# A change to a kernel

A Trainium2 kernel in Tile for eight cores. Each change is traced through the code before it is run; then its result is given, and at the end why.

## The inputs

From the reference program:

~~~python
kernel_name = 'mk_prb_d1_jaxref_r8_d39e0a'
~~~

The reference program's inputs, by name, type and shape, before any split over the cores:

~~~text
L0_attn_x: bfloat16 [4, 1024, 128]
L0_attn_w_qkv: bfloat16 [384, 128]
L0_attn_w_proj: bfloat16 [128, 128]
L0_attn_b_proj: bfloat16 [128]
L0_attn_rpe_q_table: bfloat16 [16, 8, 63]
L0_attn_rpe_k_table: bfloat16 [16, 8, 63]
L0_attn_rpe_v_table: bfloat16 [16, 63, 8]
L0_ffn_gate_w: bfloat16 [64, 128]
L0_ffn_gate_b: bfloat16 [64]
L0_ffn_w1: bfloat16 [64, 88, 128]
L0_ffn_w2: bfloat16 [64, 128, 88]
L0_ffn_w3: bfloat16 [64, 88, 128]
L0_ffn_ws1: bfloat16 [176, 128]
L0_ffn_ws2: bfloat16 [128, 176]
L0_ffn_ws3: bfloat16 [176, 128]
~~~

## The kernel

This version passes the check below. Parts that the changes do not touch are left out, as marked.

~~~python
import numpy as np
import concourse.bass as bass
import concourse.tile as tile
from concourse import mybir
BF = mybir.dt.bfloat16
F32 = mybir.dt.float32
I32 = mybir.dt.int32
U32 = mybir.dt.uint32
ACTF = mybir.ActivationFunctionType
ALU = mybir.AluOpType
AX = mybir.AxisListType
SCALE = 8 ** -0.5
EPS = 1e-5
GROUPS = [list(range(8))]
SAFE = 70.0 ** 2 / 3.0
def input_shard_spec():
    eight = ("core_a", "core_b", "hbm")
    return {
        "L0_ffn_w1": (eight, None, None),
        "L0_ffn_w2": (eight, None, None),
        "L0_ffn_w3": (eight, None, None),
    }
def units_of_bank(b):
    if b == 0:
        return [(J, J, 1, 128 * J, 0) for J in range(4)]
    if b == 1:
        return [(J, J - 1, 1, 128 * (J - 1), 0) for J in range(1, 5)]
    if b == 2:
        return [(0, 1, 1, 0, 1), (1, 2, 1, 128, 1), (2, 3, 1, 256, 1), (0, 3, 1, 384, 1)]
    if b == 3:
        return [(0, 2, 1, 0, 1), (1, 3, 1, 128, 1), (2, 0, 1, 256, 0), (3, 1, 1, 384, 0)]
    if b == 4:
        return [(3, 0, 1, 0, 0), (4, 0, 3, 128, 0)]
    return [(b, 0, 4, 0, 0)]
VIDX = {(0, J): J for J in range(8)}
VIDX.update({(1, J): 8 + J for J in range(3)})
def kernel(tc, ins, outs):
    nc = tc.nc
    V, S, G, T, Y = nc.vector, nc.scalar, nc.gpsimd, nc.tensor, nc.sync
# ... lines 40 to 43 left out
    def mm(o, l, r, start=False):
        T.matmul(o, lhsT=l, rhs=r, start=start, stop=True, skip_group_check=True)
    def view(t, offset, dims):
        a = t[:]
        return bass.AP(a.tensor, offset, [list(a.ap[0])] + [list(d) for d in dims])
    def flat(t):
        return t[:].rearrange("p a b -> p (a b)")
    with (
# ... lines 52 to 57 left out
        tc.tile_pool(name="dram", bufs=1, space=bass.MemoryType.DRAM) as D,
    ):
        def bank(shape=(128, 512), name="bk"):
            return PM.tile(list(shape), F32, name=name, tag="m")
        xt = C.tile([128, 8, 128], BF, name="xt")
        Y.dma_start(out=xt[:, 0:4], in_=x[bass.ds(pid * 512, 512), :].rearrange("(p t) c -> p t c", t=4))
        S.dma_start(out=xt[:, 4:8], in_=x[bass.ds((pid // 2) * 1024 + (1 - half) * 512, 512), :].rearrange("(p t) c -> p t c", t=4))
        wqkv = C.tile([128, 3, 128], BF, name="wqkv")
        Y.dma_start(out=wqkv[:], in_=ins["L0_attn_w_qkv"][:, :].rearrange("(a p) c -> p a c", p=128))
        rk_in = C.tile([128, 63], BF, name="rk_in")
        S.dma_start(out=rk_in[:], in_=ins["L0_attn_rpe_k_table"][:, :, :].rearrange("h d m -> (h d) m"))
        rq_in = C.tile([128, 63], BF, name="rq_in")
        Y.dma_start(out=rq_in[:], in_=ins["L0_attn_rpe_q_table"][:, :, :].rearrange("h d m -> (h d) m"))
        rv_ap = ins["L0_attn_rpe_v_table"][:, :, :]
        rvn = C.tile([1, 2, 128], BF, name="rvn")
        for j in range(2):
            Y.dma_start(out=rvn[:, j].rearrange("p (h d) -> p h d", d=8), in_=rv_ap[:, 62 * j, :][None])
        rv_in = C.tile([16, 63, 8], BF, name="rv_in")
        Y.dma_start(out=rv_in[:], in_=rv_ap)
        gw_in = C.tile([64, 128], BF, name="gw_in")
        Y.dma_start(out=gw_in[:], in_=ins["L0_ffn_gate_w"][:, :])
        gb = C.tile([128, 64], BF, name="gb")
        Y.dma_start(out=gb[:], in_=ins["L0_ffn_gate_b"][None, :].to_broadcast([128, 64]))
        wp_in = C.tile([128, 128], BF, name="wp_in")
        bp_in = C.tile([1, 128], BF, name="bp_in")
        ws1_in = C.tile([88, 2, 128], BF, name="ws1_in")
        ws3_in = C.tile([88, 2, 128], BF, name="ws3_in")
        ws2_in = C.tile([128, 176], BF, name="ws2_in")
        w1_in = C.tile([88, 8, 128], BF, name="w1_in")
        w3_in = C.tile([88, 8, 128], BF, name="w3_in")
        w2_in = C.tile([128, 8, 88], BF, name="w2_in")
        def late_loads():
            Y.dma_start(out=wp_in[:], in_=ins["L0_attn_w_proj"][:, :])
            Y.dma_start(out=bp_in[:], in_=ins["L0_attn_b_proj"][None, :])
            Y.dma_start(out=ws1_in[:], in_=ins["L0_ffn_ws1"][:, :].rearrange("(a p) c -> p a c", p=88))
            Y.dma_start(out=ws3_in[:], in_=ins["L0_ffn_ws3"][:, :].rearrange("(a p) c -> p a c", p=88))
            Y.dma_start(out=ws2_in[:], in_=ins["L0_ffn_ws2"][:, :])
            Y.dma_start(out=w1_in[:], in_=ins["L0_ffn_w1"][:, :, :].rearrange("e i c -> i e c"))
            Y.dma_start(out=w3_in[:], in_=ins["L0_ffn_w3"][:, :, :].rearrange("e i c -> i e c"))
            Y.dma_start(out=w2_in[:], in_=ins["L0_ffn_w2"][:, :, :].rearrange("e d i -> d e i"))
        def iota(shape, pattern, base, cm, name, dt=F32):
            t_ = C.tile(shape, dt, name=name)
            G.iota(t_[:], pattern, base=base, channel_multiplier=cm, allow_small_or_imprecise_dtypes=True)
            return t_
        def zero(t, eng=None):
            a = t[:]
            if len(a.shape) == 3:
                a = a.rearrange("p a b -> p (a b)")
            elif len(a.shape) == 4:
                a = a.rearrange("p a b c -> p (a b c)")
            (eng or G).memset(a.bitcast(U32), 0)
        warm = C.tile([128, 512], BF, name="warm")
        G.memset(warm[:].bitcast(U32), 0)
        def dummies(n):
            pw = bank()
            for _ in range(n):
                mm(pw[:], warm[:, 0:128], warm[:], start=True)
# ... lines 115 to 119 left out
        rtab = C.tile([128, 5, 32], F32, name="rtab")
# ... lines 121 to 127 left out
        vvs = C.tile([128, 11, 16, 32], BF, name="vv")
# ... lines 129 to 131 left out
        tq_p = C.tile([128, 320], BF, name="tq_p")
        tk_p = C.tile([128, 288], BF, name="tk_p")
# ... lines 134 to 137 left out
        kds = [C.tile([128, 4, 34, 32], BF, name=f"kd{i}") for i in range(2)]
        qds = [C.tile([128, 4, 512], BF, name=f"qd{i}") for i in range(2)]
        zero(kds[0])
        pv = PB.tile([16, 320, 8], BF, name="pv", tag="big", bufs=1)
        G.memset(pv[:].rearrange("h u d -> h (u d)").bitcast(U32), 0)
        bts = [C.tile([128, 16, 32], BF, name=f"bt{i}") for i in range(2)]
        kA, qA, tqs, tks, tvs = {}, {}, {}, {}, {}
        arr, wA = {}, {}
        PEe, DVEe = mybir.EngineType.PE, mybir.EngineType.DVE
        with tc.manual_schedule(engines={PEe, DVEe}):
            for nm in ("k", "q"):
                arr[nm] = C.tile([128, 16, 32], BF, name="arr_" + nm, tag={"k": "sG", "q": "sH"}[nm])
                zero(arr[nm], V)
            onesr = C.tile([1, 128], BF, name="onesr")
            V.memset(onesr[:], 1.0)
            ones16 = C.tile([16, 1], BF, name="ones16")
            V.memset(ones16[:], 1.0)
            odd = C.tile([128, 2], F32, name="odd")
            V.tensor_copy(odd[:, 0:1], odd_tab[:, bass.ds(pid, 1)])
            natp = C.tile([128, 1], F32, name="natp")
# ... lines 158 to 161 left out
            pint = C.tile([128, 4], I32, name="pint")
            for j, (op_, val) in enumerate(((ALU.bitwise_and, 31), (ALU.arith_shift_right, 3), (ALU.bitwise_and, 7), (ALU.bitwise_and, 63))):
                V.tensor_scalar(pint[:, j:j + 1], iopi[:], val, None, op0=op_)
            perm = C.tile([128, 128], BF, name="perm")
            V.tensor_scalar(perm[:], iof[:], natp[:], None, op0=ALU.is_equal)
            pf = C.tile([128, 4], F32, name="pf")
            V.tensor_copy(pf[:], pint[:])
            r31, pdiv8, pmod8, pmod64 = (pf[:, j:j + 1] for j in range(4))
            ident = C.tile([128, 128], BF, name="ident")
            V.tensor_scalar(ident[:], iof[:], iop[:], None, op0=ALU.is_equal)
            hm = C.tile([128, 16], F32, name="hm")
            V.tensor_scalar(hm[:], iof[:, :16], pdiv8, None, op0=ALU.is_equal)
            V.tensor_scalar(arr["k"][:, :, 0:8], iof[:].rearrange("p (h d) -> p h d", d=8), iop[:], None, op0=ALU.is_equal)
            def rsqrt(va, n, name, fill=()):
                fill = list(fill)
                def other():
                    if fill:
                        fill.pop(0)()
                yi = C.tile([128, n], I32, name=name + "_yi")
                V.tensor_scalar(yi[:], va.bitcast(I32), 1, None, op0=ALU.logical_shift_right)
                other()
                y = C.tile([128, n], F32, name=name + "_y")
                V.tensor_scalar(y[:].bitcast(I32), yi[:], -1, 0x5F3759DF, op0=ALU.mult, op1=ALU.add)
                other()
                t_ = C.tile([128, n], F32, name=name + "_t")
# ... lines 187 to 196 left out
            def norm(src, n, name, fill=()):
                st = C.tile([128, n, 6], F32, name=name + "_st")
                mv = C.tile([128, n, 2], F32, name=name + "_mv")
                for t in range(n):
                    V.bn_stats(st[:, t], src[t])
                for t in range(n):
                    V.bn_aggr(mv[:, t], st[:, t])
                va = C.tile([128, n], F32, name=name + "_va")
                V.tensor_scalar(va[:], mv[:, :, 1], EPS, None, op0=ALU.add)
                return mv, rsqrt(va[:], n, name, fill)
            rk = C.tile([128, 63], F32, name="rk")
            rq = C.tile([128, 63], F32, name="rq")
            blend = {}
            def eff1(nm, src):
                blend[nm] = C.tile([128, 63], F32, name=nm + "_t")
                V.tensor_scalar(blend[nm][:], src[:], is_even, None, op0=ALU.mult)
            def eff2(nm, src, dst):
                V.scalar_tensor_tensor(dst[:], src[:, ::-1], is_odd, blend[nm][:], op0=ALU.mult, op1=ALU.add)
            def arow(nm, row, tab, m):
                V.tensor_scalar(arr[nm][:, :, row], hm[:], tab[:, m:m + 1], SCALE, op0=ALU.mult, op1=ALU.mult)
            oh32 = C.tile([128, 32], F32, name="oh32")
            rtmp = C.tile([128, 5, 32], F32, name="rtmp")
            rowi = C.tile([128, 5], F32, name="rowi")
            fill = [
# ... lines 221 to 223 left out
                lambda: V.tensor_scalar(oh32[:], iof[:, :32], r31, None, op0=ALU.is_equal),
                lambda: V.tensor_tensor(rtmp[:], rtab[:], oh32[:].unsqueeze(1).to_broadcast([128, 5, 32]), op=ALU.mult),
            ]
            dummies(16)
            mv, rs = norm([xt[:, t] for t in range(8)], 8, "ln", fill)
            nmr = C.tile([128, 8], F32, name="nmr")
            V.scalar_tensor_tensor(nmr[:], mv[:, :, 0], -1.0, rs[:], op0=ALU.mult, op1=ALU.mult)
            xnb = C.tile([128, 1024], BF, name="xnb", tag="sA")
            for t in (4, 5, 6):
                S.activation(xnb[:, t * 128:t * 128 + 128], xt[:, t], ACTF.Identity, scale=rs[:, t:t + 1], bias=nmr[:, t:t + 1])
            for t in (7, 0, 1, 2, 3):
                V.tensor_scalar(xnb[:, t * 128:t * 128 + 128], xt[:, t], mv[:, t, 0:1], rs[:, t:t + 1], op0=ALU.subtract, op1=ALU.mult)
            V.tensor_reduce(rowi[:], rtmp[:], axis=AX.X, op=ALU.add)
            kon, qm0, qc0, qm1, qc1 = (rowi[:, j:j + 1] for j in range(5))
            wT = C.tile([128, 3, 128], BF, name="wT")
            pT = bank((128, 4, 128))
            for i in range(3):
                mm(pT[:, i], wqkv[:, i], ident[:], start=(i == 0))
            S.copy(wT[:], pT[:, 0:3])
            dummies(8)
            pA = {}
            for nm, i in (("k", 1), ("q", 0)):
                wA[nm] = C.tile([128, 512], BF, name="wA_" + nm)
                pA[nm] = bank()
                mm(pA[nm][:], wqkv[:, i], flat(arr[nm]), start=True)
                S.copy(wA[nm][:, 0:128], pA[nm][:, 0:128])
                V.tensor_copy(wA[nm][:, 128:512], pA[nm][:, 128:512])
            xnT = C.tile([128, 1024], BF, name="xnT")
# ... lines 252 to 257 left out
            def project(g, *halves):
                if halves[0]:
                    kA[g] = PB.tile([128, 1024], BF, name="kA", bufs=2)
                    qA[g] = PB.tile([128, 2, 512], BF, name="qA", bufs=2)
                for hf in halves:
                    p_ = bank()
                    mm(p_[:], wA["k"][:, g * 128:g * 128 + 128], xnT[:, hf * 512:hf * 512 + 512], start=True)
                    S.activation(kA[g][:, hf * 512:hf * 512 + 512], p_[:], ACTF.Identity, bias=kon)
                    if hf:
                        p_ = bank()
                        mm(p_[:], wA["q"][:, g * 128:g * 128 + 128], xnT[:, 0:512], start=True)
                        V.tensor_scalar(qA[g][:, 0], p_[:], qm0, qc0, op0=ALU.mult, op1=ALU.add)
                        V.tensor_scalar(qA[g][:, 1, 128:512], p_[:, 128:512], qm1, qc1, op0=ALU.mult, op1=ALU.add)
            project(0, 1, 0)
        k8_d = D.tile([8, 16, 544], BF, name="k8_d")
        q8_d = D.tile([8, 16, 512], BF, name="q8_d")
        k8 = C.tile([128, 1024], BF, name="k8", tag="sD")
        q8 = C.tile([128, 512], BF, name="q8", tag="sE")
        tq_d = D.tile([8, 16, 320], BF, name="tq_d")
        tk_d = D.tile([8, 16, 288], BF, name="tk_d")
        mask16 = C.tile([128, 512], BF, name="mask16")
        sel = C.tile([128, 32], BF, name="sel")
        def near_k():
            p_ = bank()
            mm(p_[:], wT[:, 1], xnT[:, 0:512], start=True)
            V.tensor_copy(k8[:, 0:512], p_[:])
            p_ = bank()
            mm(p_[:], wT[:, 1], xnT[:, 512:1024], start=True)
            S.copy(k8[:, 512:1024], p_[:])
            Y.dma_start(out=k8_d[:].rearrange("d h n -> h d n"), in_=k8[:, 0:544])
        def near_q():
            p_ = bank()
            mm(p_[:], wT[:, 0], xnT[:, 0:512], start=True)
            V.tensor_scalar(q8[:], p_[:], SCALE, None, op0=ALU.mult)
            Y.dma_start(out=q8_d[:].rearrange("d h n -> h d n"), in_=q8[:])
        def near_tables():
            V.tensor_scalar(tk_p[:, 127:188], rq[:, 1:62], rq[:, 0:1], SCALE, op0=ALU.subtract, op1=ALU.mult)
            V.tensor_scalar(tk_p[:, 188:286], rq[:, 62:63].to_broadcast([128, 98]), rq[:, 0:1], SCALE, op0=ALU.subtract, op1=ALU.mult)
            V.tensor_scalar(tk_p[:, 0:30], rq[:, 32:62], rq[:, 62:63], SCALE, op0=ALU.subtract, op1=ALU.mult)
            Y.dma_start(out=tk_d[:].rearrange("d h u -> h d u"), in_=tk_p[:])
            V.tensor_scalar(tq_p[:, 97:158], rk[:, 1:62], rk[:, 62:63], None, op0=ALU.subtract)
            V.tensor_scalar(tq_p[:, 0:97], rk[:, 0:1].to_broadcast([128, 97]), rk[:, 62:63], None, op0=ALU.subtract)
            V.tensor_scalar(tq_p[:, 287:317], rk[:, 1:31], rk[:, 0:1], None, op0=ALU.subtract)
            Y.dma_start(out=tq_d[:].rearrange("d h u -> h d u"), in_=tq_p[:])
            l15 = C.tile([128, 1], F32, name="l15")
            V.tensor_scalar(l15[:], pdiv8, -1.0, 15.0, op0=ALU.mult, op1=ALU.add)
            V.tensor_scalar(mask16[:], io16[:], l15[:], None, op0=ALU.is_equal)
            V.tensor_scalar(sel[:], iof[:, :32], pmod8, None, op0=ALU.is_equal)
        def expand(g, masks=True):
            krep = PB.tile([128, 4, 544], BF, name="krep", tag="rep", bufs=1)
            qrep = PB.tile([128, 4, 512], BF, name="qrep", tag="rep", bufs=1)
            tqs[g] = PB.tile([128, 4, 320], BF, name="tqx", bufs=2)
            tks[g] = PB.tile([128, 4, 288], BF, name="tkx", bufs=2)
            for dst, d_, n, step in ((krep, k8_d, 544, 0), (tks[g], tk_d, 288, 1), (qrep, q8_d, 512, 0), (tqs[g], tq_d, 320, 1)):
                a = d_[:]
                m = 4 * n - 16 * step
                src = bass.AP(a.tensor, a.offset + 4 * g * n, [[step, 16], [16 * n, 8], [1, m]])
                Y.dma_start(out=flat(dst)[:, 0:m], in_=src)
            kd, qd = kds[g % 2], qds[g % 2]
            V.tensor_tensor(kd[:, :, :, 0:16], krep[:].rearrange("p h (b l) -> p h b l", l=16), mask16[:, 0:16].unsqueeze(1).unsqueeze(1).to_broadcast([128, 4, 34, 16]), op=ALU.mult)
            (V if g == 0 else G).tensor_tensor(qd[:], qrep[:], mask16[:].unsqueeze(1).to_broadcast([128, 4, 512]), op=ALU.mult)
        rvt = C.tile([1, 2, 128], F32, name="rvt")
        rvrow = C.tile([1, 2, 128], BF, name="rvrow")
        def value_rows():
            V.tensor_scalar(rvt[:], rvn[:, ::-1], is_even[:1], None, op0=ALU.mult)
            V.scalar_tensor_tensor(rvrow[:], rvn[:], is_odd[:1], rvt[:], op0=ALU.mult, op1=ALU.add)
        def values(side, J0, n):
            p_ = bank((128, 4, 128))
            for k_ in range(n):
                J = J0 + k_
                mm(p_[:, k_], xnT[:, J * 128:J * 128 + 128], wT[:, 2], start=(k_ == 0))
                mm(p_[:, k_], onesr[:], rvrow[:, side])
            i = VIDX[(side, J0)]
            V.tensor_copy(vvs[:, i:i + n, :, 0:8], p_[:, 0:n].rearrange("p n (h d) -> p n h d", d=8))
        pv_d = D.tile([16, 320, 8], BF, name="pv_d")
        def value_tables():
            rv_t = C.tile([16, 63, 8], F32, name="rv_t")
            V.tensor_scalar(rv_t[:], rv_in[:], is_even[:16], None, op0=ALU.mult)
            rv = C.tile([16, 63, 8], F32, name="rv")
            V.scalar_tensor_tensor(rv[:], rv_in[:, ::-1, :], is_odd[:16], rv_t[:], op0=ALU.mult, op1=ALU.add)
            G.tensor_tensor(pv[:, 97:158], rv[:, 1:62], rv[:, 62:63].to_broadcast([16, 61, 8]), op=ALU.subtract)
            G.tensor_tensor(pv[:, 0:97], rv[:, 0:1].to_broadcast([16, 97, 8]), rv[:, 62:63].to_broadcast([16, 97, 8]), op=ALU.subtract)
            G.tensor_tensor(pv[:, 287:317], rv[:, 1:31], rv[:, 0:1].to_broadcast([16, 30, 8]), op=ALU.subtract)
            Y.dma_start(out=pv_d[:], in_=pv[:])
            for i in range(2):
                zero(bts[i])
            zero(kds[1])
        def load_tv(g):
            a = pv_d[:]
            tvs[g] = PB.tile([128, 4, 190, 8], BF, name="tvx", bufs=2)
            src = bass.AP(a.tensor, a.offset + 4 * g * 320 * 8, [[8, 128], [320 * 8, 4], [1, 190 * 8]])
            Y.dma_start(out=tvs[g][:].rearrange("p h u d -> p h (u d)"), in_=src)
        pidf = C.tile([128, 1], F32, name="pidf")
        ident32 = C.tile([128, 128], F32, name="ident32")
        upper = C.tile([128, 128], BF, name="upper")
        asel = C.tile([128, 4, 128], BF, name="asel")
        iob = C.tile([128, 512], BF, name="iob")
        def late_constants():
            V.tensor_copy(pidf[:], pid_tab[:, bass.ds(pid, 1)])
            V.tensor_scalar(ident32[:], iof[:], iop[:], None, op0=ALU.is_equal)
            V.tensor_scalar(upper[:], iof[:], iop[:], None, op0=ALU.is_ge)
            zero(asel)
            V.tensor_scalar(asel[:].rearrange("p g (h r) -> p (g h) r", r=32)[:, :, 0:8], iof[:].rearrange("p (h d) -> p h d", d=8), iop[:], None, op0=ALU.is_equal)
            G.iota(iob[:], [[1, 512]], base=-256, channel_multiplier=0, allow_small_or_imprecise_dtypes=True)
        wpP = C.tile([128, 4, 128], BF, name="wpP")
        oT = [C.tile([128, 2, 512], BF, name=f"oT{g}") for g in range(4)]
        def scores(items, ps):
            uns = [units_of_bank(b) for b, h in items]
            for n in range(4):
                for k_, (b, h) in enumerate(items):
                    if n < len(uns[k_]):
                        J, it, nit, col, side = uns[k_][n]
                        g, r = h // 4, 32 * (h % 4)
                        mm(ps[:, k_, col:col + 128 * nit], kA[g][r:r + 32, J * 128:J * 128 + 128], qA[g][r:r + 32, side, it * 128:(it + nit) * 128], start=(n == 0))
        def op(grp, n, o, l, r, start=False):
            return (grp, max(n, 60), lambda: mm(o, l, r, start=start))
# ... lines 374 to 381 left out
            def kb(grp, col, n, jb, sec, c):
                blk = view(kd, (hh * 34 + jb) * 32 + 16 * sec, [[1, 32]])
                ops.append(op(grp, n, ps[32 * grp:32 * grp + 32, col:col + n], blk, tk[:, hh, c:c + n]))
            def qb(cb, c, t0, nt):
                for grp in range(4):
                    ops.append(op(grp, 16 * nt, p4[32 * grp:32 * grp + 32, 0:nt, 16 * cb:16 * cb + 16], tq[:, hh, c + 32 * grp:c + 32 * grp + 32], qh[:, t0:t0 + nt, cb, :]))
# ... lines 388 to 407 left out
        def value_ops(b, h, pr, av, started):
            ops = []
            r = 32 * (h % 4)
            for J, it, nit, col, side in units_of_bank(b):
                ops.append(op(h % 4, 128 * nit, av[r:r + 32, it * 128:(it + nit) * 128], vvs[:, VIDX[(side, J)], h, :], pr[:, col:col + 128 * nit], start=(h not in started)))
                started.add(h)
            return ops
# ... lines 415 to 418 left out
            def part(cb, lo, t0, nt, src, first=False):
                for grp in range(4):
                    l = tvs[h // 4][:, h % 4, lo + 4 * grp:lo + 4 * grp + 4, :].rearrange("p u d -> p (u d)")
                    ops.append(op(grp, 16 * nt, t4[32 * grp:32 * grp + 32, t0:t0 + nt, 16 * cb:16 * cb + 16], l, src[:, 0:nt, 16 * cb:16 * cb + 16], start=first))
# ... lines 423 to 429 left out
        def run_ops(ops):
            queues = [[o for o in ops if o[0] == grp] for grp in range(4)]
            at, t_ = [0] * 4, [0] * 4
            while True:
                live = [grp for grp in range(4) if at[grp] < len(queues[grp])]
                if not live:
                    break
                grp = min(live, key=lambda k_: (t_[k_], k_))
                _, cost, call = queues[grp][at[grp]]
                call()
                at[grp] += 1
                t_[grp] += cost
        def finish_group(g, av):
            at = W.tile([128, 512], F32, name="at", bufs=1)
            V.transpose(at[:], av[:])
            a3 = at[:].rearrange("p (n r) -> p n r", r=32)
            rec = W.tile([128, 16], F32, name="rec", bufs=2)
            V.reciprocal(rec[:], a3[:, :, 8])
            bt = bts[g % 2]
            V.tensor_tensor(bt[:, :, 0:8], a3[:, :, 0:8], rec[:].unsqueeze(2).to_broadcast([128, 16, 8]), op=ALU.mult)
            V.transpose(oT[g][:, 0], flat(bt))
            V.tensor_copy(oT[g][:, 1], oT[g][:, 0, ::-1])
        SIZES = [3, 2]
        def attend(groups, orders, hooks):
# ... lines 454 to 459 left out
            while len(done_groups) < len(groups):
                ops = []
                fresh = []
                if pos < len(items):
# ... lines 464 to 467 left out
                    ps = PS.tile([128, big, 512], F32, name=f"s{big}", tag=f"s{big}", bufs=1)
# ... lines 469 to 475 left out
                    pr = PB.tile([128, 3, 512], BF, name="pr", bufs=8)
# ... lines 477 to 487 left out
                while ready and count < 5:
                    b, h = ready[0]
                    g = h // 4
                    if g not in avs:
                        if any(k_ not in done_groups for k_ in avs):
                            break
                        avs[g] = PAV.tile([128, 512], F32, name="av")
# ... lines 495 to 505 left out
                for h, te in masks:
                    tm = W.tile([128, 512], BF, name="tm", bufs=3)
# ... lines 508 to 513 left out
                todo.append(fresh)
                if len(todo) >= (2 if step > 3 else 9):
                    while len(todo) > 1:
                        ready += todo.pop(0)
                for f in hooks.get(step, ()):
                    f()
                step += 1
        FAR = [5, 6, 7, 4, 3, 0, 1, 2]
        STAG = [[0, 1, 2, 5, 6, 7, 3, 4], [5, 0, 1, 2, 6, 7, 3, 4], [5, 6, 7, 0, 1, 2, 3, 4], [5, 6, 7, 3, 0, 1, 2, 4]]
        orders = [[FAR] * 4, STAG, STAG, STAG]
        E = {}
        gx = C.tile([128, 512], F32, name="gx", tag="sF")
        gxb = C.tile([128, 512], BF, name="gxb")
        gwT = C.tile([128, 64], F32, name="gwT")
        cum_d = D.tile([8, 8, 512], BF, name="cum_d")
        def softmax64(pl, n, name):
            mx = C.tile([128, n], F32, name=name + "_mx")
            V.tensor_reduce(mx[:], pl, axis=AX.X, op=ALU.max)
            sc = C.tile([128, n, 64], F32, name=name + "_sc")
            V.tensor_tensor(sc[:], pl, mx[:].unsqueeze(2).to_broadcast([128, n, 64]), op=ALU.subtract)
            S.activation(sc[:], sc[:], ACTF.Exp)
            sm = C.tile([128, n], F32, name=name + "_sm")
            V.tensor_reduce(sm[:], sc[:], axis=AX.X, op=ALU.add)
            V.reciprocal(sm[:], sm[:])
            return sc, sm
        def gate1a():
            for t in range(4):
                E["xn32", t] = C.tile([128, 128], F32, name=f"xn32_{t}")
                G.tensor_scalar(E["xn32", t][:], xt[:, t], mv[:, t, 0:1], rs[:, t:t + 1], op0=ALU.subtract, op1=ALU.mult)
        def gate1b():
            p_ = bank()
            mm(p_[:, 0:64], gw_in[:], ident[:64, :64], start=True)
            V.tensor_copy(gwT[:], p_[:, 0:64])
            pg = bank((128, 4, 128))
            for t in range(4):
                mm(pg[:, t], E["xn32", t][:], ident32[:], start=(t == 0))
            V.tensor_copy(gx[:].rearrange("p (q t) -> p q t", t=4), pg[:].rearrange("p t q -> p q t"))
            G.tensor_copy(gxb[:], gx[:])
        def gate2a():
            pl = bank((128, 4, 64))
# ... lines 554 to 556 left out
            mt = C.tile([128, 4, 64], F32, name="mt")
            top = C.tile([128, 4, 8], F32, name="top")
            msel = C.tile([128, 4, 64], BF, name="msel")
# ... lines 560 to 564 left out
        def gate2b():
            msel = E["msel"]
            pc = bank((64, 4, 128))
            for t in range(4):
                mm(pc[:, t], msel[:, t], upper[:], start=(t == 0))
            cum = C.tile([64, 512], BF, name="cum", tag="sE")
            V.tensor_copy(cum[:], flat(pc))
            with tc.collective(replica_groups=GROUPS, shared_outs=[cum_d[:]], sems=1) as cc:
                (recv,) = cc.sems
                cc.remote_dma_broadcast_einops(cum_d[:], cum[:], remote_sem=recv, rearrange="R (S e) f -> S e R f")
                cc.wait_inc(recv, 16, acquire=[cum_d[:]])
        w1T = C.tile([128, 8, 88], BF, name="w1T")
        w3T = C.tile([128, 8, 88], BF, name="w3T")
        s1T = C.tile([128, 2, 88], BF, name="s1T")
        s3T = C.tile([128, 2, 88], BF, name="s3T")
        s2T = C.tile([88, 2, 128], BF, name="s2T")
        def weights_up(src, dst, e0):
            p_ = bank((128, 4, 88))
            for e in range(4):
                mm(p_[:, e], src[:, e0 + e], ident[:88, :88], start=(e == 0))
            V.tensor_copy(dst[:, e0:e0 + 4], p_[:])
        def weights_down(e0):
            if e0 == 0:
                E["w2T"] = C.tile([88, 8, 128], BF, name="w2T", tag="sA")
            w2T = E["w2T"]
            p_ = bank((88, 4, 128))
            for e in range(4):
                mm(p_[:, e], w2_in[:, e0 + e], ident[:], start=(e == 0))
            V.tensor_copy(w2T[:, e0:e0 + 4], p_[:])
        def weights_shared():
            p_ = bank((128, 4, 88))
            for a in range(2):
                mm(p_[:, a], ws1_in[:, a], ident[:88, :88], start=(a == 0))
                mm(p_[:, 2 + a], ws3_in[:, a], ident[:88, :88])
            V.tensor_copy(s1T[:], p_[:, 0:2])
            V.tensor_copy(s3T[:], p_[:, 2:4])
            p_ = bank((88, 4, 128))
            for a in range(2):
                mm(p_[:, a], ws2_in[:, a * 88:a * 88 + 88], ident[:], start=(a == 0))
            V.tensor_copy(s2T[:], p_[:, 0:2])
        def weights_out():
            wpT = C.tile([128, 128], BF, name="wpT")
            p_ = bank((128, 4, 128))
            mm(p_[:, 0], wp_in[:], ident[:], start=True)
            V.tensor_copy(wpT[:], p_[:, 0])
            E["wpT"] = wpT
        def weights_out2():
            wpT = E["wpT"]
            p_ = bank((128, 4, 128))
            for g in range(4):
                mm(p_[:, g], asel[:, g], wpT[:], start=(g == 0))
            V.tensor_copy(wpP[:], p_[:])
        def swiglu(p1, p3, name, tag=None):
            th = W.tile([88, 512], F32, name="th", bufs=1)
            S.activation(th[:], p1, ACTF.Tanh, scale=0.5)
            V.scalar_tensor_tensor(th[:], th[:], 1.0, p1, op0=ALU.add, op1=ALU.mult)
            h_ = C.tile([88, 512], BF, name=name, tag=tag or name)
            V.scalar_tensor_tensor(h_[:], th[:], 0.5, p3, op0=ALU.mult, op1=ALU.mult)
            return h_
        hs = {}
        def shared_up(a):
            p1 = bank((88, 512))
            mm(p1[:], s1T[:, a], gxb[:], start=True)
            p3 = bank((88, 512))
            mm(p3[:], s3T[:, a], gxb[:], start=True)
            hs[a] = swiglu(p1[:], p3[:], f"hs{a}", ("sG", "sH")[a])
        def shared_down():
            E["acc"] = acc = C.tile([128, 4, 128], F32, name="acc", tag="sF")
            pz = bank((128, 4, 128))
            for t in range(4):
                mm(pz[:, t], onesr[:], bp_in[:], start=(t == 0))
                for a in range(2):
                    mm(pz[:, t], hs[a][:, t::4], s2T[:, a])
            V.tensor_tensor(acc[:], pz[:], xt[:, 0:4], op=ALU.add)
        flag = C.tile([1, 1], I32, name="flag")
        m4 = C.tile([16, 5], F32, name="m4")
        def bound(part):
            if part == 0:
                E["hmb"] = C.tile([128, 16], BF, name="hmb")
                V.tensor_copy(E["hmb"][:], hm[:])
                E["sq"] = []
                for j, (src, lo_, n, sc_) in enumerate(((q8, 0, 512, 1.0), (k8, 0, 512, 1.0), (k8, 512, 512, 1.0), (rk, 0, 63, 1.0), (rq, 0, 63, SCALE))):
                    sq = C.tile([128, n], BF, name=f"sq{j}")
                    G.tensor_tensor(sq[:], src[:, lo_:lo_ + n], src[:, lo_:lo_ + n], op=ALU.mult)
                    E["sq"].append(sq)
            if part == 1:
                for j in range(5):
                    p_ = bank()
                    n = 63 if j > 2 else 512
                    mm(p_[:16, 0:n], E["hmb"][:], E["sq"][j][:], start=True)
                    V.tensor_reduce(m4[:, j:j + 1], p_[:16, 0:n], axis=AX.X, op=ALU.max)
            if part == 2:
                b_ = C.tile([16, 4], F32, name="b_")
                V.tensor_tensor(b_[:, 0:1], m4[:, 1:2], m4[:, 2:3], op=ALU.max)
                V.tensor_tensor(b_[:, 1:2], b_[:, 0:1], m4[:, 3:4], op=ALU.add)
                V.tensor_tensor(b_[:, 1:2], b_[:, 1:2], m4[:, 0:1], op=ALU.mult)
                V.scalar_tensor_tensor(b_[:, 0:1], b_[:, 0:1], SCALE * SCALE, m4[:, 4:5], op0=ALU.mult, op1=ALU.mult)
                V.tensor_tensor(b_[:, 0:1], b_[:, 0:1], b_[:, 1:2], op=ALU.add)
                okb = C.tile([16, 1], BF, name="okb")
                V.tensor_scalar(okb[:], b_[:, 0:1], SAFE, None, op0=ALU.is_le)
                p_ = bank()
                mm(p_[:1, 0:1], okb[:], ones16[:], start=True)
                V.tensor_scalar(flag[:], p_[:1, 0:1], -1.0, 16.0, op0=ALU.mult, op1=ALU.add)
        def slots1():
            crows = cum_d[:].rearrange("e r (k f) -> (e r k) f", f=128)
            E["crows"] = crows
            cr = C.tile([128, 2, 128], BF, name="cr")
            G.dma_start(out=cr[:], in_=crows.rearrange("(a p) f -> p a f", p=128))
            u32t = C.tile([128, 32], F32, name="u32t")
            G.tensor_scalar(u32t[:], iof[:, :32], r31, None, op0=ALU.is_ge)
            ei = C.tile([128, 2], I32, name="ei")
            V.tensor_scalar(ei[:, 0:1], iopi[:], 5, None, op0=ALU.arith_shift_right)
            V.tensor_scalar(ei[:, 1:2], iopi[:], 6, None, op0=ALU.arith_shift_right)
            ef = C.tile([128, 2], F32, name="ef")
            V.tensor_copy(ef[:], ei[:])
            slot_e = iota([128, 2, 128], [[2, 2], [1, 2], [0, 64]], 0, 0, "slot_e")
            esel = C.tile([128, 2, 128], BF, name="esel")
# ... lines 682 to 685 left out
        def slots2():
            cr, u32t, esel, e_of, crows = (E[k_] for k_ in ("cr", "u32t", "esel", "e_of", "crows"))
            pre = bank((128, 4, 32))
            cw = C.tile([128, 2, 32], BF, name="cw")
# ... lines 690 to 693 left out
            full_t = C.tile([128, 4, 32], F32, name="full_t")
            V.tensor_scalar(full_t[:], pre[:], pmod64, None, op0=ALU.is_le)
            ntile = C.tile([128, 4], F32, name="ntile")
            V.tensor_reduce(ntile[:], full_t[:], axis=AX.X, op=ALU.add)
            V.tensor_tensor(full_t[:], full_t[:], pre[:], op=ALU.mult)
            rank = C.tile([128, 4], F32, name="rank")
            V.tensor_reduce(rank[:], full_t[:], axis=AX.X, op=ALU.max)
            V.tensor_scalar(rank[:], rank[:], -1.0, pmod64, op0=ALU.mult, op1=ALU.add)
            rowf = C.tile([128, 4], F32, name="rowf")
            V.tensor_scalar(rowf[:], ntile[:], 31.0, None, op0=ALU.min)
            V.scalar_tensor_tensor(rowf[:], e_of[:], 32.0, rowf[:], op0=ALU.mult, op1=ALU.add)
            rowu = C.tile([128, 4], U32, name="rowu")
            V.tensor_copy(rowu[:], rowf[:])
            gr = C.tile([128, 4, 128], BF, name="gr")
# ... lines 708 to 710 left out
        def slots3():
            ntile, rank, gr = E["ntile"], E["rank"], E["gr"]
            tin_f = C.tile([128, 4], F32, name="tin_f")
            junk = C.tile([128, 128], BF, name="junk")
            for k_ in range(4):
                V.tensor_scalar(junk[:], gr[:, k_], rank[:, k_:k_ + 1], 0.0, op0=ALU.is_le, op1=ALU.add, accum_out=tin_f[:, k_:k_ + 1])
            tok = C.tile([128, 4], F32, name="tok")
            V.scalar_tensor_tensor(tok[:], ntile[:], 128.0, tin_f[:], op0=ALU.mult, op1=ALU.add)
            toku = C.tile([128, 4], U32, name="toku")
            tokc = C.tile([128, 4], F32, name="tokc")
            V.tensor_scalar(tokc[:], tok[:], 4095.0, None, op0=ALU.min)
            V.tensor_copy(toku[:], tokc[:])
            xe = C.tile([128, 4, 128], BF, name="xe")
# ... lines 724 to 726 left out
        E["ally"] = ally = PB.tile([128, 8, 528], BF, name="ally", tag="big", bufs=1)
        def expert1a():
            xe = E["xe"]
            emv, ers = norm([xe[:, k_] for k_ in range(4)], 4, "eln")
            E["xn"] = [C.tile([128, 128], BF, name=f"xne{k_}") for k_ in range(4)]
            for k_ in range(4):
                V.tensor_scalar(E["xn"][k_][:], xe[:, k_], emv[:, k_, 0:1], ers[:, k_:k_ + 1], op0=ALU.subtract, op1=ALU.mult)
        def expert1b():
            xeT = C.tile([128, 512], BF, name="xeT")
            pe = bank((128, 4, 128))
            for k_ in range(4):
                mm(pe[:, k_], E["xn"][k_][:], ident[:], start=(k_ == 0))
            V.tensor_copy(xeT[:], flat(pe))
            E["xeT"] = xeT
        def expert2():
            xeT, e_of = E["xeT"], E["e_of"]
            gwTb = C.tile([128, 64], BF, name="gwTb")
# ... lines 744 to 748 left out
            eg = C.tile([128, 4], F32, name="eg")
            V.scalar_tensor_tensor(eg[:], pidf[:].to_broadcast([128, 4]), 8.0, e_of[:], op0=ALU.mult, op1=ALU.add)
            wsl = C.tile([128, 4], F32, name="wsl")
            for k_ in range(4):
                oh = W.tile([128, 64], F32, name="oh")
# ... lines 754 to 756 left out
            E["wsl"] = wsl
        def expert3():
            xeT = E["xeT"]
            p1 = bank((88, 512))
            p3 = bank((88, 512))
            for p_, w_ in ((p1, w1T), (p3, w3T)):
                for e in range(8):
                    mm(p_[:, 64 * e:64 * e + 64], w_[:, e], xeT[:, 64 * e:64 * e + 64], start=(e == 0))
            E["he"] = swiglu(p1[:], p3[:], "he", "sC")
        def expert4():
# ... lines 767 to 771 left out
            pay = C.tile([128, 4, 132], BF, name="pay")
# ... lines 773 to 776 left out
            V.tensor_copy(pay[:, :, 129], E["tin_f"][:])
            with tc.collective(replica_groups=GROUPS, shared_outs=[ally[:]], sems=1) as cc:
                (recv,) = cc.sems
                cc.remote_dma_broadcast_einops(ally[:], flat(pay), remote_sem=recv, repeat="R p f -> S p R f")
                cc.wait_inc(recv, 16, acquire=[ally[:]])
        al4 = ally[:].rearrange("p r (k f) -> p (r k) f", f=132)
        yT = C.tile([128, 512], BF, name="yT")
        def combine1():
            rel = C.tile([128, 32], F32, name="rel")
            V.scalar_tensor_tensor(rel[:], al4[:, :, 128], 128.0, al4[:, :, 129], op0=ALU.mult, op1=ALU.add)
            offs = C.tile([128, 1], F32, name="offs")
            V.tensor_scalar(offs[:], pidf[:], -512.0, -256.0, op0=ALU.mult, op1=ALU.add)
            V.tensor_scalar(rel[:], rel[:], offs[:], None, op0=ALU.add)
            E["rel"] = rel
            E["pm"] = bank()
        def combine2(s0):
            for s_ in range(s0, s0 + 4):
                ohs = W.tile([128, 512], BF, name="ohs", bufs=4)
                V.tensor_scalar(ohs[:], iob[:], E["rel"][:, s_:s_ + 1], None, op0=ALU.is_equal)
                mm(E["pm"][:], al4[:, s_, 0:128], ohs[:], start=(s_ == 0))
        def combine3():
            V.tensor_copy(yT[:], E["pm"][:])
        lo = half * 512
        def project_out(po, gs, first):
            for g in gs:
                of = oT[g][:].rearrange("p a n -> p (a n)")
                for t in range(4):
                    mm(po[:, t], of[:, bass.ds(lo + t, 128, step=4)], wpP[:, g], start=(first and g == gs[0] and t == 0))
        def early_out():
            E["base"] = base = C.tile([128, 4, 128], F32, name="base", tag="sD")
            po = bank((128, 4, 128))
            for t in range(4):
                mm(po[:, t], yT[:, t::4], ident[:], start=(t == 0))
            project_out(po, (0, 1, 2), False)
            V.tensor_tensor(base[:], E["acc"][:], po[:], op=ALU.add)
        hooks = {
            0: [near_k, value_rows], 1: [near_q, near_tables, lambda: expand(0)], 2: [lambda: values(0, 4, 4), value_tables, lambda: load_tv(0)],
            3: [lambda: values(0, 0, 4)], 4: [lambda: values(1, 0, 3), late_loads, late_constants],
            5: [gate1a], 7: [gate1b], 8: [gate2a], 11: [gate2b], 9: [lambda: project(1, 1)], 10: [lambda: project(1, 0), lambda: expand(1)],
            12: [weights_shared, lambda: load_tv(1)], 13: [lambda: shared_up(0)], 14: [lambda: shared_up(1)], 17: [shared_down],
            15: [slots1, lambda: bound(0)], 16: [slots2, lambda: bound(1)], 18: [weights_out, lambda: bound(2)], 19: [weights_out2],
            20: [slots3, lambda: project(2, 1)], 21: [lambda: project(2, 0), lambda: expand(2)], 22: [lambda: load_tv(2), lambda: weights_up(w1_in, w1T, 0)],
            23: [lambda: weights_up(w1_in, w1T, 4)], 24: [lambda: weights_up(w3_in, w3T, 0), expert1a], 25: [lambda: weights_up(w3_in, w3T, 4)],
            26: [expert1b], 27: [lambda: weights_down(0)], 28: [expert2, lambda: weights_down(4)], 29: [expert3], 32: [expert4],
            33: [lambda: project(3, 1)], 34: [lambda: project(3, 0), lambda: expand(3)], 35: [lambda: load_tv(3)],
            38: [combine1, lambda: combine2(0)], 39: [lambda: combine2(4)], 40: [lambda: combine2(8)], 41: [lambda: combine2(12)], 42: [lambda: combine2(16)],
            43: [lambda: combine2(20)], 44: [lambda: combine2(24)], 45: [lambda: combine2(28)], 47: [combine3], 49: [early_out],
        }
        with tc.manual_schedule(engines={mybir.EngineType.PE}):
            attend([0, 1, 2, 3], orders, hooks)
        po = bank((128, 4, 128))
        project_out(po, (3,), True)
        fin = C.tile([128, 512], BF, name="fin")
        V.tensor_tensor(fin[:], flat(E["base"]), flat(po), op=ALU.add)
        every = PB.tile([128, 8, 512], BF, name="every", tag="big", bufs=1)
        with tc.collective(replica_groups=GROUPS, shared_outs=[every[:]], sems=1) as cc:
            (recv,) = cc.sems
            cc.remote_dma_broadcast_einops(every[:], fin[:], remote_sem=recv, repeat="R p f -> S p R f")
            cc.wait_inc(recv, 16, acquire=[every[:]])
        o_ap = out[:, :, :]
        dst = bass.AP(o_ap.tensor, 0, [[512, 128], [65536, 8], [1, 512]])
        Y.dma_start(out=dst, in_=every[:])
~~~

## The check

Each version is built for the chip and then run in the instruction-level simulator with its race detector on. The run must end, and the outputs must be finite and agree with the reference within bounds. A version can fail by a data race, a semaphore race, a deadlock, NaN or inf, wrong values, a read of memory that it has not written, or a refusal by the build. The simulator fills memory that was never written with NaN and refuses most reads of bytes that still belong to an earlier tile. Tile gives a tile its slot at its first write; tiles of one tag take their slots in the order in which the code first writes them, while other ready work may be reordered; a deadlock over slots is found when the kernel is built.

## Change 1, to the kernel above

~~~diff
--- before.py
+++ after.py
@@ -141,10 +141,10 @@
         pv = PB.tile([16, 320, 8], BF, name="pv", tag="big", bufs=1)
         G.memset(pv[:].rearrange("h u d -> h (u d)").bitcast(U32), 0)
         bts = [C.tile([128, 16, 32], BF, name=f"bt{i}") for i in range(2)]
-        kA, qA, tqs, tks, tvs = {}, {}, {}, {}, {}
+        kA, qA, tqs, tks, tvs, E = {}, {}, {}, {}, {}, {}
         arr, wA = {}, {}
-        PEe, DVEe = mybir.EngineType.PE, mybir.EngineType.DVE
-        with tc.manual_schedule(engines={PEe, DVEe}):
+        ORDERED = {mybir.EngineType.PE, mybir.EngineType.DVE, mybir.EngineType.Activation, mybir.EngineType.SP}
+        with tc.manual_schedule(engines=ORDERED):
             for nm in ("k", "q"):
                 arr[nm] = C.tile([128, 16, 32], BF, name="arr_" + nm, tag={"k": "sG", "q": "sH"}[nm])
                 zero(arr[nm], V)
@@ -235,11 +235,6 @@
                 V.tensor_scalar(xnb[:, t * 128:t * 128 + 128], xt[:, t], mv[:, t, 0:1], rs[:, t:t + 1], op0=ALU.subtract, op1=ALU.mult)
             V.tensor_reduce(rowi[:], rtmp[:], axis=AX.X, op=ALU.add)
             kon, qm0, qc0, qm1, qc1 = (rowi[:, j:j + 1] for j in range(5))
-            wT = C.tile([128, 3, 128], BF, name="wT")
-            pT = bank((128, 4, 128))
-            for i in range(3):
-                mm(pT[:, i], wqkv[:, i], ident[:], start=(i == 0))
-            S.copy(wT[:], pT[:, 0:3])
             dummies(8)
             pA = {}
             for nm, i in (("k", 1), ("q", 0)):
@@ -268,7 +263,15 @@
                         mm(p_[:], wA["q"][:, g * 128:g * 128 + 128], xnT[:, 0:512], start=True)
                         V.tensor_scalar(qA[g][:, 0], p_[:], qm0, qc0, op0=ALU.mult, op1=ALU.add)
                         V.tensor_scalar(qA[g][:, 1, 128:512], p_[:, 128:512], qm1, qc1, op0=ALU.mult, op1=ALU.add)
+            for t in range(4):
+                E["xn32", t] = C.tile([128, 128], F32, name=f"xn32_{t}", tag=f"sx{t}")
+                G.tensor_scalar(E["xn32", t][:], xt[:, t], mv[:, t, 0:1], rs[:, t:t + 1], op0=ALU.subtract, op1=ALU.mult)
             project(0, 1, 0)
+            wT = C.tile([128, 3, 128], BF, name="wT")
+            pT = bank((128, 4, 128))
+            for i in range(3):
+                mm(pT[:, i], wqkv[:, i], ident[:], start=(i == 0))
+            S.copy(wT[:], pT[:, 0:3])
         k8_d = D.tile([8, 16, 544], BF, name="k8_d")
         q8_d = D.tile([8, 16, 512], BF, name="q8_d")
         k8 = C.tile([128, 1024], BF, name="k8", tag="sD")
@@ -304,18 +307,22 @@
             V.tensor_scalar(mask16[:], io16[:], l15[:], None, op0=ALU.is_equal)
             V.tensor_scalar(sel[:], iof[:, :32], pmod8, None, op0=ALU.is_equal)
         def expand(g, masks=True):
-            krep = PB.tile([128, 4, 544], BF, name="krep", tag="rep", bufs=1)
-            qrep = PB.tile([128, 4, 512], BF, name="qrep", tag="rep", bufs=1)
+            krep = PB.tile([128, 4, 544], BF, name="krep", bufs=1)
+            qrep = PB.tile([128, 4, 512], BF, name="qrep", bufs=1)
             tqs[g] = PB.tile([128, 4, 320], BF, name="tqx", bufs=2)
             tks[g] = PB.tile([128, 4, 288], BF, name="tkx", bufs=2)
-            for dst, d_, n, step in ((krep, k8_d, 544, 0), (tks[g], tk_d, 288, 1), (qrep, q8_d, 512, 0), (tqs[g], tq_d, 320, 1)):
+            for dst, d_, n, step in ((krep, k8_d, 544, 0), (qrep, q8_d, 512, 0), (tks[g], tk_d, 288, 1), (tqs[g], tq_d, 320, 1)):
                 a = d_[:]
                 m = 4 * n - 16 * step
                 src = bass.AP(a.tensor, a.offset + 4 * g * n, [[step, 16], [16 * n, 8], [1, m]])
                 Y.dma_start(out=flat(dst)[:, 0:m], in_=src)
-            kd, qd = kds[g % 2], qds[g % 2]
+            E["krep", g], E["qrep", g] = krep, qrep
+        def mask_k(g):
+            kd, krep = kds[g % 2], E["krep", g]
             V.tensor_tensor(kd[:, :, :, 0:16], krep[:].rearrange("p h (b l) -> p h b l", l=16), mask16[:, 0:16].unsqueeze(1).unsqueeze(1).to_broadcast([128, 4, 34, 16]), op=ALU.mult)
-            (V if g == 0 else G).tensor_tensor(qd[:], qrep[:], mask16[:].unsqueeze(1).to_broadcast([128, 4, 512]), op=ALU.mult)
+        def mask_q(g):
+            qd, qrep = qds[g % 2], E["qrep", g]
+            V.tensor_tensor(qd[:], qrep[:], mask16[:].unsqueeze(1).to_broadcast([128, 4, 512]), op=ALU.mult)
         rvt = C.tile([1, 2, 128], F32, name="rvt")
         rvrow = C.tile([1, 2, 128], BF, name="rvrow")
         def value_rows():
@@ -521,25 +528,20 @@
         FAR = [5, 6, 7, 4, 3, 0, 1, 2]
         STAG = [[0, 1, 2, 5, 6, 7, 3, 4], [5, 0, 1, 2, 6, 7, 3, 4], [5, 6, 7, 0, 1, 2, 3, 4], [5, 6, 7, 3, 0, 1, 2, 4]]
         orders = [[FAR] * 4, STAG, STAG, STAG]
-        E = {}
         gx = C.tile([128, 512], F32, name="gx", tag="sF")
-        gxb = C.tile([128, 512], BF, name="gxb")
+        gxb = C.tile([128, 512], BF, name="gxb", tag="sK")
         gwT = C.tile([128, 64], F32, name="gwT")
         cum_d = D.tile([8, 8, 512], BF, name="cum_d")
         def softmax64(pl, n, name):
             mx = C.tile([128, n], F32, name=name + "_mx")
             V.tensor_reduce(mx[:], pl, axis=AX.X, op=ALU.max)
-            sc = C.tile([128, n, 64], F32, name=name + "_sc")
+            sc = C.tile([128, n, 64], F32, name=name + "_sc", tag="sI")
             V.tensor_tensor(sc[:], pl, mx[:].unsqueeze(2).to_broadcast([128, n, 64]), op=ALU.subtract)
             S.activation(sc[:], sc[:], ACTF.Exp)
             sm = C.tile([128, n], F32, name=name + "_sm")
             V.tensor_reduce(sm[:], sc[:], axis=AX.X, op=ALU.add)
             V.reciprocal(sm[:], sm[:])
             return sc, sm
-        def gate1a():
-            for t in range(4):
-                E["xn32", t] = C.tile([128, 128], F32, name=f"xn32_{t}")
-                G.tensor_scalar(E["xn32", t][:], xt[:, t], mv[:, t, 0:1], rs[:, t:t + 1], op0=ALU.subtract, op1=ALU.mult)
         def gate1b():
             p_ = bank()
             mm(p_[:, 0:64], gw_in[:], ident[:64, :64], start=True)
@@ -728,7 +730,7 @@
         def expert1a():
             xe = E["xe"]
             emv, ers = norm([xe[:, k_] for k_ in range(4)], 4, "eln")
-            E["xn"] = [C.tile([128, 128], BF, name=f"xne{k_}") for k_ in range(4)]
+            E["xn"] = [C.tile([128, 128], BF, name=f"xne{k_}", tag=f"sx{k_}") for k_ in range(4)]
             for k_ in range(4):
                 V.tensor_scalar(E["xn"][k_][:], xe[:, k_], emv[:, k_, 0:1], ers[:, k_:k_ + 1], op0=ALU.subtract, op1=ALU.mult)
         def expert1b():
@@ -780,7 +782,6 @@
                 cc.remote_dma_broadcast_einops(ally[:], flat(pay), remote_sem=recv, repeat="R p f -> S p R f")
                 cc.wait_inc(recv, 16, acquire=[ally[:]])
         al4 = ally[:].rearrange("p r (k f) -> p (r k) f", f=132)
-        yT = C.tile([128, 512], BF, name="yT")
         def combine1():
             rel = C.tile([128, 32], F32, name="rel")
             V.scalar_tensor_tensor(rel[:], al4[:, :, 128], 128.0, al4[:, :, 129], op0=ALU.mult, op1=ALU.add)
@@ -795,7 +796,8 @@
                 V.tensor_scalar(ohs[:], iob[:], E["rel"][:, s_:s_ + 1], None, op0=ALU.is_equal)
                 mm(E["pm"][:], al4[:, s_, 0:128], ohs[:], start=(s_ == 0))
         def combine3():
-            V.tensor_copy(yT[:], E["pm"][:])
+            E["yT"] = C.tile([128, 512], BF, name="yT", tag="sK")
+            V.tensor_copy(E["yT"][:], E["pm"][:])
         lo = half * 512
         def project_out(po, gs, first):
             for g in gs:
@@ -806,23 +808,55 @@
             E["base"] = base = C.tile([128, 4, 128], F32, name="base", tag="sD")
             po = bank((128, 4, 128))
             for t in range(4):
-                mm(po[:, t], yT[:, t::4], ident[:], start=(t == 0))
+                mm(po[:, t], E["yT"][:, t::4], ident[:], start=(t == 0))
             project_out(po, (0, 1, 2), False)
             V.tensor_tensor(base[:], E["acc"][:], po[:], op=ALU.add)
         hooks = {
-            0: [near_k, value_rows], 1: [near_q, near_tables, lambda: expand(0)], 2: [lambda: values(0, 4, 4), value_tables, lambda: load_tv(0)],
-            3: [lambda: values(0, 0, 4)], 4: [lambda: values(1, 0, 3), late_loads, late_constants],
-            5: [gate1a], 7: [gate1b], 8: [gate2a], 11: [gate2b], 9: [lambda: project(1, 1)], 10: [lambda: project(1, 0), lambda: expand(1)],
-            12: [weights_shared, lambda: load_tv(1)], 13: [lambda: shared_up(0)], 14: [lambda: shared_up(1)], 17: [shared_down],
-            15: [slots1, lambda: bound(0)], 16: [slots2, lambda: bound(1)], 18: [weights_out, lambda: bound(2)], 19: [weights_out2],
-            20: [slots3, lambda: project(2, 1)], 21: [lambda: project(2, 0), lambda: expand(2)], 22: [lambda: load_tv(2), lambda: weights_up(w1_in, w1T, 0)],
-            23: [lambda: weights_up(w1_in, w1T, 4)], 24: [lambda: weights_up(w3_in, w3T, 0), expert1a], 25: [lambda: weights_up(w3_in, w3T, 4)],
-            26: [expert1b], 27: [lambda: weights_down(0)], 28: [expert2, lambda: weights_down(4)], 29: [expert3], 32: [expert4],
-            33: [lambda: project(3, 1)], 34: [lambda: project(3, 0), lambda: expand(3)], 35: [lambda: load_tv(3)],
-            38: [combine1, lambda: combine2(0)], 39: [lambda: combine2(4)], 40: [lambda: combine2(8)], 41: [lambda: combine2(12)], 42: [lambda: combine2(16)],
-            43: [lambda: combine2(20)], 44: [lambda: combine2(24)], 45: [lambda: combine2(28)], 47: [combine3], 49: [early_out],
+            0: [near_k, value_rows],
+            1: [near_q, near_tables, lambda: expand(0)],
+            2: [lambda: values(0, 4, 4), value_tables],
+            3: [lambda: values(0, 0, 4), lambda: load_tv(0), late_constants],
+            4: [lambda: values(1, 0, 3), gate1b],
+            5: [late_loads], 8: [lambda: expand(1)],
+            6: [gate2a],
+            7: [lambda: mask_k(0), lambda: mask_q(0)],
+            9: [gate2b],
+            10: [lambda: project(1, 1), lambda: load_tv(1)],
+            11: [lambda: project(1, 0), lambda: mask_k(1), lambda: mask_q(1)], 12: [weights_shared],
+            13: [lambda: shared_up(0)],
+            14: [slots1],
+            15: [lambda: shared_up(1)],
+            16: [slots2, lambda: expand(2)],
+            17: [shared_down, lambda: bound(0)],
+            18: [lambda: load_tv(2), lambda: bound(1)],
+            20: [lambda: project(2, 1), lambda: bound(2)],
+            21: [slots3, lambda: project(2, 0)],
+            22: [lambda: mask_k(2), lambda: weights_up(w1_in, w1T, 0)],
+            23: [lambda: mask_q(2), lambda: weights_up(w1_in, w1T, 4)],
+            24: [weights_out],
+            25: [lambda: weights_up(w3_in, w3T, 0)],
+            26: [weights_out2, lambda: weights_up(w3_in, w3T, 4)],
+            27: [expert1a, lambda: expand(3)],
+            28: [lambda: weights_down(0)],
+            29: [expert1b, lambda: load_tv(3)],
+            30: [lambda: weights_down(4)],
+            31: [expert2],
+            32: [expert3],
+            33: [lambda: project(3, 1), lambda: mask_k(3)],
+            34: [lambda: project(3, 0), lambda: mask_q(3)],
+            35: [expert4],
+            41: [combine1, lambda: combine2(0)],
+            42: [lambda: combine2(4)],
+            43: [lambda: combine2(8)],
+            44: [lambda: combine2(12)],
+            45: [lambda: combine2(16)],
+            46: [lambda: combine2(20)],
+            47: [lambda: combine2(24)],
+            48: [lambda: combine2(28)],
+            50: [combine3],
+            52: [early_out],
         }
-        with tc.manual_schedule(engines={mybir.EngineType.PE}):
+        with tc.manual_schedule(engines=ORDERED):
             attend([0, 1, 2, 3], orders, hooks)
         po = bank((128, 4, 128))
         project_out(po, (3,), True)
~~~

### Trace

1. The hunks in order.
 - `E` moves to the top. `ORDERED` adds Activation and SP to PE and DVE for the first block, and is used for `attend`, where only PE was fixed.
 - The `wT` transpose (one bank of tag "m") moves behind `project(0, 1, 0)`. `xn32_t` moves into the first block, just before `project(0, 1, 0)`, with tags `sx0`..`sx3`.
 - `krep` and `qrep` leave tag "rep" for a slot each. `expand` keeps only the four DMAs; `mask_k` and `mask_q` do the multiplies, all on V.
 - New shared tags: `sK` (`gxb`, `yT`), `sI` (`sc` twice), `sx` (`xn32`, `xne`).
 - The hook table is renumbered, the last entry being step 52.

2. Names. `E` exists before `E["xn32", t]` is stored and the second `E = {}` is gone, so the entries survive. `gate1a` is removed together with its hook. `E["krep", g]` is stored by `expand(g)` and read by the masks: 1 then 7, 8 then 11, 16 then 22/23, 27 then 33/34. `wT` is first read on the printed lines by `near_k`, step 0. `E["yT"]` is made at 50 and read at 52. Each name exists when used.

3. Step arithmetic. `SIZES = [3, 2]`, taken as alternating since the item-list lines are left out. Items through step n are 3, 5, 8, 10, 13, 15, 18, 20 for n = 0..7. Thirty are gone after step 11, so item 32, the first of group 1, falls in step 12. Item 64 falls in step 25 and item 96 in step 38. After step 50 the count is 26·3 + 25·2 = 128.

4. Is `mask_k(0)`, `mask_q(0)` at step 7 too late? `FAR` starts 5, 6, 7, 4, 3, and the diagonal bank 0 comes sixth. If the heads take turns, as the staggered lists and `32 * (h % 4)` suggest, bank 0 begins at item 20, step 8, right after the hooks of step 7. Head-major order would reach bank 0 at item 5, step 2, with `qds` unwritten. The deciding lines of `attend` and `near_ops` are left out; the printed `STAG`, which offsets the near banks between heads, speaks for turns. Open only in that unseen part.

5. Later groups. `mask_k(1)`, `mask_q(1)` and `project(1, 0)` at 11 precede item 32 in step 12. Group 2 has `mask_q(2)` at 23 against step 25; group 3 has 34 against 38. `kds[0]` is rewritten at 22, while group 0's scores end by step 12. `zero(kds[1])` at step 2 precedes 11. All margins are positive.

6. Slots on SP, now in code order. `expand(1)` at 8 rewrites the single `krep` slot, whose reader `mask_k(0)` stands at 7; `expand(2)` at 16 follows 11; `expand(3)` at 27 follows 23. `tqx`/`tkx` have two slots: `expand(2)` takes group 0's, read in near work up to step 12, and `expand(3)` at 27 takes group 1's, whose scores end in step 25. `load_tv(2)` at 18 and `load_tv(3)` at 29 wait for table reads of groups 0 and 1. Even if SP stalled there, those PE reads need nothing behind them on SP, so no cycle closes.

7. Values in the first trips. `todo` is held until `step > 3`, so the first pops come at the end of step 4 and the first value work is in step 5. `load_tv(0)` at 3 and `values(1, 0, 3)` at 4 stand before it. `pr` has eight slots; the one for step 8 needs step 0's, consumed in step 5 at five items a trip.

8. Fixed DVE order and tag `sE`. `cum` (V, step 9) takes the slot of `q8`, yet `bound(0)` reads `q8` at step 17 in `G.tensor_tensor(sq[:], ...)`. Does V wait for something behind itself? That read is on GpSimd, which is not in `ORDERED`; it needs only `q8`, ready since step 1, and `sq0` has its own slot. The V copy to `hmb` is not its input. The scheduler may place it early, so V at step 9 is released. The inversion existed before (11 against 15) and now spans eight steps; no edge returns from G to V.

9. Other shared tags. `sx`: `xn32` is read by PE in `gate1b` (4), `xne` is written at 27. `sK`: `gxb` is read in `shared_up` at 13 and 15, `yT` is written at 50. `sF`: `gx` is read in `gate2a` (6), `acc` is written at 17. `sD`: `base` at 52 follows the `k8` reads of `bound(0)`. `sI`: the first `sc` belongs to `gate2a`, the second to `expert2` at 31; readers inside those are left out. Every printed reader precedes the next owner.

10. Producers before consumers after renumbering. `late_constants` 3 makes `ident32` for `gate1b` 4 and `upper` for `gate2b` 9. `late_loads` 5 precedes `weights_shared` 12. The cum collective at 9 precedes `slots1` 14, `slots2` 16, `slots3` 21, `expert1a` 27, `expert1b` 29, `expert2` 31, `expert3` 32. `w1T` and `w3T` are complete at 26, `w2T` at 30, before `expert4` 35. `combine1` at 41 follows the `ally` collective. The order holds.

11. PSUM. `E["pm"]` is held from 41 to 50; no hook in between calls `bank()`, and `early_out` comes at 52. All other banks taken in a hook are read out within it, so as far as the hooks go fixed code order on PE, ACT and DVE is itself a valid order.

12. Does the loop reach step 52? Step 50 appends the last three items. Step 51 appends an empty list and pops them to `ready`; step 52 is the first to compute their values. The last group cannot be done earlier, so step 52's hooks run and `E["base"]` exists for `fin`. The margin is one step, but sufficient.

13. Operands and space. `mask_q` on V is SBUF to SBUF bf16, both inputs starting in partition 0; the Trainium skill warns only of two SBUF inputs in different quadrants. Growth is 4096 bytes for `qrep`, less 1024 (`sx`), 1024 (`sI`) and 1024 (`sK`): about 1 KiB per partition. The total cannot be formed, as allocations are left out.

14. Weighing. No fault is certain on any printed line. The riskiest new access is the near work's read of `qds[0]` at step 8, closed by `7: [lambda: mask_k(0), lambda: mask_q(0)]` if the heads take turns. Next comes V's wait for the `q8` slot, closed by GpSimd staying outside `ORDERED`. A pass is expected; the remaining risk is a slot deadlock or an early read in the unseen lines.

Verdict before the run: it passes the check (chance of passing: 80 in 100).

### Result

The version passed the check.

## Why change 1 passed

A near version read memory that it had not written, or went out of bounds:

~~~text
concourse.bass_interp.WorkerFailure: Worker process crashed during simulation: 1 (exit code 1), 2 (exit code 1), 3 (exit code 1), 4 (exit code 1), 5 (exit code 1), 6 (exit code 1), 7 (exit code 1), 8 (exit code 1)
Worker 1 raised RuntimeError: Attempt to read data for sbuf tensor qd1_180 (id: 36) accessed memory that's uninitialized
(The other workers' errors are in this exception's `raised`, and on stderr.)
~~~

From that version to this one:

~~~diff
--- before.py
+++ after.py
@@ -823,5 +823,5 @@
             9: [gate2b],
             10: [lambda: project(1, 1), lambda: load_tv(1)],
-            11: [lambda: project(1, 0), weights_shared], 12: [lambda: mask_k(1), lambda: mask_q(1)],
+            11: [lambda: project(1, 0), lambda: mask_k(1), lambda: mask_q(1)], 12: [weights_shared],
             13: [lambda: shared_up(0)],
             14: [slots1],
~~~

It could most easily have broken at the first group 1 item, which needs `kds[1]` and `qds[1]`. With `SIZES = [3, 2]` taken in turn, the trips through step 11 take 30 items, so step 12 takes items 30, 31 and 32. Item 32 begins group 1, and its bank is 0, since `STAG[0]` starts with 0: near work. In code order a trip's hooks come at its end: `for f in hooks.get(step, ()): f()` stands just before `step += 1`.

The line that keeps it right is `11: [lambda: project(1, 0), lambda: mask_k(1), lambda: mask_q(1)]`. It writes both buffers at the end of step 11.

The near version differs in having the two masks at 12, after that trip's near work in code order; `weights_shared`, which it has at 11, touches neither buffer. `kds[1]` was already zeroed by `zero(kds[1])`, but no printed line writes `qds[1]` before `mask_q(1)`. That fits the message, which names `qd1_180` as uninitialized. The reader is not named; likely it is the near matmul on `qh` in `qb`.

The deciding rule, from the code and the message: a tile's first write must come before its first read in code order. The old kernel was safe because `expand(1)` at step 10 held the multiply itself.

On a chip. No chip run of this version is shown, and a pass in the simulator leaves that open.

The trace in hindsight. The forecast was right. Step 5 decided it: `mask_q(1)` at 11 against item 32 in step 12. The item counts of step 3 recount correctly.

Step 8, "no edge returns from G to V": the write of `cum` on V itself waits for GpSimd's read of `q8`; only a closed cycle is missing.

Step 13, "the Trainium skill warns only of two SBUF inputs in different quadrants": it also says that a Vector instruction with two SBUF inputs, whatever their quadrants, contends with a GpSimd one that reads SBUF, a cost in time.

Step 14 ranked `qds[0]` first; the near run broke at `qds[1]`, which in the passing version has the same one-trip margin and in the near version none.

The pass settles the doubts on head order, slots and space in the simulator and build. Steps 3, 4, 9, 11 and 13 leaned on left-out lines, step 8 on a guess about the scheduler.

To carry over. When a multiply is split off from its loads into separately numbered hooks, compute the trip in which the group's first near work is issued, and check that each mask's hook belongs to an earlier trip, since a trip's hooks come after its own work in code order.
